# A change to a kernel

A Trainium2 kernel in raw Bass. Each change is traced through the code before it is run; then its result is given, and at the end why.

## The inputs

The reference program's inputs, by name, type and shape:

~~~text
x: float32 [6250, 64]
src: int32 [200000]
dst: int32 [200000]
edge_attr_16: float32 [200000, 16]
edge_attr_32: float32 [200000, 32]
L0_gnn_msg_w1: float32 [3, 144, 64]
L0_gnn_msg_b1: float32 [3, 64]
L0_gnn_msg_w2: float32 [3, 64, 64]
L0_gnn_msg_b2: float32 [3, 64]
L0_gnn_upd_w: float32 [3, 128, 64]
L0_gnn_upd_b: float32 [3, 64]
L1_gnn_W_f: float32 [160, 64]
L1_gnn_b_f: float32 [64]
L1_gnn_W_s: float32 [160, 64]
L1_gnn_b_s: float32 [64]
L1_gnn_gamma: float32 [64]
L1_gnn_beta: float32 [64]
L3_gnn_u: float32 [256, 64]
L3_gnn_W1: float32 [96, 128]
L3_gnn_b1: float32 [128]
L3_gnn_W2: float32 [192, 64]
L3_gnn_b2: float32 [64]
~~~

## The kernel

This version passes the check below. Parts that the changes do not touch are left out, as marked.

~~~python
from contextlib import ExitStack, contextmanager
import concourse.bass as bass
from concourse import mybir
F32 = mybir.dt.float32
I32 = mybir.dt.int32
BF16 = mybir.dt.bfloat16
FP16 = mybir.dt.float16
ALU = mybir.AluOpType
ACT = mybir.ActivationFunctionType
AX = mybir.AxisListType.X
P = 128
N = 6250
E = 200000
D = 64
E16, E32 = 16, 32
# ... lines 16 to 18 left out
NW = -(-N // P)
NPAD = NW * P
LASTW = N - (NW - 1) * P
GT = 4
GE = GT * P
RUNS = (E + (GT - 1) * NW * NW) // GT
NG = -(-(RUNS + NW * (P - 1)) // P)
NG += -NG % 8
NS = NG * GE
NRUN = NG * P
CF = E // P
TAIL = E - P * CF
OC = 8
NOCT = -(-(CF + 1) // OC)
C = NOCT * OC
LAST = CF - (NOCT - 1) * OC
assert 0 <= LAST < OC and TAIL > 0 and NOCT % 2 == 0
WB = 52
PADKEY = 60 * P
assert NW <= WB < PADKEY // P
RW = 56
SRC_F, DST_F, SRC_I, DST_I, HERE, THERE = range(6)
A16, A32 = 6, 6 + E16
# ... lines 42 to 45 left out
FILL = 114
assert (NS // P) % FILL == 0
def build(nc, x, src, dst, ea16, ea32, w1, b1, w2, b2, wu, bu, wf, bf, ws, bs, gamma, beta, v1, c1, v2, c2, out):
    ctx = ExitStack()
    def sb(name, shape, dt=F32):
        return ctx.enter_context(nc.sbuf_tensor(name, shape, dt))
    stage_sems = [[]]
    def sem(name):
        stage_sems[-1].append(nc.alloc_semaphore(name))
        return stage_sems[-1][-1]
    @contextmanager
    def new_stage():
        stage_sems.append([])
        yield
        nc.clear_and_free_semaphores(stage_sems.pop())
        nc.all_engine_barrier()
    def dram(name, shape, dt=F32):
        return nc.dram_tensor(name, shape, dt, kind="Internal").ap()
    with ctx:
        by_src = dram("by_src", [NS, RW])
# ... lines 66 to 71 stand in the diff
        iota_f = sb("iota_f", [P, P])
        iota_b = sb("iota_b", [P, P], BF16)
        ident = sb("ident", [P, P])
        ident_b = sb("ident_b", [P, P], BF16)
# ... lines 76 to 80 left out
        window_of = sb("window_of", [1, 2, 4 * P], I32)
        window_base = sb("window_base", [P, 2, 4 * P])
# ... lines 83 to 104 left out
        banks = [ctx.enter_context(nc.psum_tensor(f"bank{i}", [P, 512], F32)) for i in range(7)]
        bank_bf = ctx.enter_context(nc.psum_tensor("bank_bf", [P, 1024], BF16))
# ... lines 107 to 109 left out
        def then(dve, ins):
            vector_count[0] += 1
            ins.then_inc(vector_step, 1)
            dve.wait_ge(vector_step, vector_count[0])
        def rolling(eng, steps, width, last_lag, tick):
            lead = -(-(width + last_lag) // width)
            whole = steps // width
            def at(i, k):
                def part(lag):
                    s = i * width + (k - lag)
                    if isinstance(i, int) and not 0 <= s < steps:
                        return None
                    return (k - lag) % width, s, i * width + (k - lag + 1), i + ((k - lag) // width + 1)
# ... lines 123 to 130 left out
        def at_least(eng, s, value, scale=1):
            if isinstance(value, int) and value <= 0:
                return
            eng.wait_ge(s, value * scale)
        def by_slot(eng, steps, width, f):
            for h in range(width):
                f(h, 0)
            with eng.Fori(1, steps // width) as i:
                for h in range(width):
                    f(h, i)
            for h in range(steps % width):
                f(h, steps // width)
        order = ExitStack()
        def ob(name, shape, dt=F32):
            return order.enter_context(nc.sbuf_tensor(name, shape, dt))
# ... lines 146 to 150 left out
        hots = [ob(f"hots{k}", [P, 2 * OC, WB], BF16) for k in range(2)]
# ... lines 152 to 164 left out
        before = ob("before", [P, 4, NW])
# ... lines 166 to 171 left out
        fill = ob("fill", [P, FILL, RW])
# ... lines 173 to 187 left out
        filled, filled_dst = sem("filled"), sem("filled_dst")
# ... lines 189 to 196 left out
        with ExitStack() as stack:
# ... lines 198 to 228 left out
            def _(sp):
# ... lines 230 to 234 left out
                def spread(v):
# ... lines 236 to 271 left out
                for o in range(2):
# ... lines 273 to 278 left out
                    sp.dma_start(window_of[:, o, :], window_row[o]).then_inc(windows_out[o], 16)
                    sp.dma_start(window_base[:, o, :], base_row[o].broadcast_to([P, 4 * P])).then_inc(windows_out[o], 16)
                    sp.wait_ge(windows_out[o], 64)
            @block.scalar
# ... lines 283 to 292 stand in the diff
                then(dve, dve.memset(keys_i[0][:, CF:C], PADKEY))
                dve.memset(keys_i[1][:, CF:C], PADKEY).then_inc(keys_in, 1)
                dve.memset(place[:], 0.0)
                then(dve, dve.memset(tables[0][:], 0.0))
# ... lines 297 to 418 left out
        def sort_edges():
            rec = [ob(f"sort_rec{h}", [P, OC, RW]) for h in range(2)]
            st16 = [ob(f"st16_{h}", [P, OC, E16]) for h in range(2)]
            st32 = [ob(f"st32_{h}", [P, OC, E32]) for h in range(2)]
            slots = [ob(f"slots{h}", [P, OC], I32) for h in range(2)]
# ... lines 424 to 427 left out
            here = ob("here", [P, 4, 2])
# ... lines 429 to 444 left out
            def compared(t):
                bank, at, width = blocks[t]
                return same[bank][:, at:at + width]
            with nc.Block() as block:
                @block.sync
                def _(sp):
                    def load(h, i):
                        at_least(sp, copied[h], 4 * i)
                        cols = bass.ds((2 * i + h) * OC, OC)
                        sp.dma_start(st16[h][:], e16_c[:, cols, :]).then_inc(staged[h], 16)
                        sp.dma_start(st32[h][:], e32_c[:, cols, :]).then_inc(staged[h], 16)
# ... lines 456 to 459 left out
                    sp.dma_start(st32[h][0:TAIL, LAST, :], ea32[P * CF:, :]).then_inc(tail_in, 16)
                    sp.wait_ge(tail_in, 32)
                    cols = slice((steps - 1) * OC, (steps - 1) * OC + LAST)
                    sp.dma_start(st16[h][:, 0:LAST, :], e16_c[:, cols, :]).then_inc(staged[h], 16)
# ... lines 464 to 469 stand in the diff
                        act.activation(r[:, :, THERE], ones[:, 0:OC], ACT.Copy, scale=0.0).then_inc(s["constant"], 1)
                    act.wait_ge(s["constant"], 2)
                    def tick(part):
                        if p := part(0):
# ... lines 474 to 476 left out
                            act.activation(hots_t[h][:], bank_bf[0:2 * WB, :], ACT.Copy).then_inc(s["turned_sb"], 1)
                        if p := part(0):
# ... lines 479 to 481 left out
                            cols = bass.ds(st * OC, OC)
                            act.activation(rec[h][:, :, A16:A16 + E16], st16[h][:], ACT.Copy).then_inc(copied[h], 1)
                            act.activation(rec[h][:, :, A32:A32 + E32], st32[h][:], ACT.Copy).then_inc(copied[h], 1)
                            act.activation(rec[h][:, :, SRC_F:DST_F + 1], both_f[:, cols, :], ACT.Copy).then_inc(copied[h], 1)
# ... lines 486 to 524 left out
                def _(dve):
# ... lines 526 to 573 left out
                    def tick(part):
                        if p := part(0):
                            h, st, n, nth = p
                            at_least(dve, s["hots_turned"], n - 2)
                            at_least(dve, s["picked"], 2 * (n - 2))
                            window_hots(dve, hots[h], st * OC).then_inc(s["hots_ready"], 1)
                        if p := part(1):
                            h, st, n, nth = p
                            for u in range(2):
                                grow(n, u)
                                rank_low(h, n, u)
                                pick(h, n, u)
                                settle(h, n, nth, u)
                    rolling(dve, steps, 2, 1, tick)
                @block.tensor
                def _(pe):
                    def tick(part):
# ... lines 591 to 598 left out
                        if p := part(0):
                            h, st, n, nth = p
                            pe.wait_ge(s["turned_sb"], n)
                            for u in range(2):
# ... lines 603 to 610 left out
                                cols = hots_t[h][:, 4 * u * P:4 * (u + 1) * P]
                                for t in range(4):
                                    to, width = compared(t), (t + 1) * P
                                    pe.matmul(to, lhsT=cols[:, t * P:width], rhs=cols[:, 0:width], start=True, stop=False,
                                              skip_group_check=True)
# ... lines 616 to 620 left out
                                for c in range(4):
                                    for q in range(2):
                                        last = pe.matmul(looked[u][:, c * 2 * NW:(c + 1) * 2 * NW],
                                                         lhsT=cols[0:WB, c * P:(c + 1) * P],
                                                         rhs=tables[u][:, q, :, :].rearrange("p o w -> p (o w)"),
# ... lines 626 to 631 stand in the diff
            steps = NG // MG
            rec = [ob(f"move_rec{h}", [P, MG, GT * RW]) for h in range(W)]
            ids_i = ob("run_ids_i", [P, MG], I32)
            spare = ob("spare", [P, MG])
# ... lines 636 to 642 stand in the diff
            runs_out = by_dst.rearrange("(r j) f -> r (j f)", j=GT)
            with nc.Block() as block:
                @block.sync
                def _(sp):
                    def load(h, i):
                        at_least(sp, moved[h], 16 * MG * i)
# ... lines 649 to 654 stand in the diff
                    def write(h, i):
# ... lines 656 to 661 stand in the diff
                                out=runs_out, out_offset=bass.IndirectOffsetOnAxis(ap=target[h][:, g:g + 1], axis=0),
                                in_=rec[h][:, g, :], in_offset=None).then_inc(moved[h], 16)
                    pool.wait_ge(filled_dst, 16 * (NS // P // FILL))
                    by_slot(pool, steps, W, write)
                    for h in range(W):
                        pool.wait_ge(moved[h], 16 * MG * len(range(h, steps, W)))
                @block.vector
                def _(dve):
                    dve.wait_ge(s["ids"], 1)
                    then(dve, dve.tensor_copy(spare[:], ids_i[:]))
                    def aim(h, i):
                        n = i * W + h + 1
                        dve.wait_ge(rec_in[h], 16 * (i + 1))
                        at_least(dve, s["aimed"], n - 1)
                        at_least(dve, s["next"], n - 1)
                        dve.scalar_tensor_tensor(out=past[:], in0=rec[h][:, :, SRC_F], scalar=0.0, in1=spare[:],
                                                 op0=ALU.is_lt, op1=ALU.mult).then_inc(s["past"], 1)
                        dve.tensor_copy(here[:], rec[h][:, :, HERE].bitcast(I32)).then_inc(s["here"], 1)
                        dve.tensor_scalar(rec[h][:, :, THERE].bitcast(I32), spare[:], float(-NRUN), None,
                                          ALU.add).then_inc(s["noted"], 1)
                        dve.wait_ge(s["past"], n)
                        dve.wait_ge(s["here"], n)
# ... lines 684 to 689 stand in the diff
            sort_edges()
        with new_stage():
            move_runs()
        order.close()
        far_rows = sb("far_rows", [P, WC, 2 * D])
        NEARB = sb("NEARB", [P, NW, 3, 2 * D], BF16)
        ACC2 = sb("ACC2", [P, NW, E32 + 1])
        NEAR = sb("NEAR", [P, NW, 2 * D])
        ACC = sb("ACC", [P, NW, D])
        H = sb("H", [P, NW, D])
# ... lines 700 to 702 left out
        S = NEAR[:, :, 0:D]
# ... lines 704 to 729 left out
        def split(dve, rows, width):
            for q in range(3):
                then(dve, dve.tensor_copy(NEARB[:, :, q, 0:width], rows))
                if q < 2:
                    then(dve, dve.tensor_tensor(rows, rows, NEARB[:, :, q, 0:width], ALU.subtract))
# ... lines 735 to 737 left out
                def _(dve):
                    steps(dve)
                @block.scalar
                def _(act):
                    take_roots(act)
        def linear(name, weight, width, k_rows, near, near_width, far=None):
            staged, turned = sem(name + "_staged"), sem(name + "_turned")
            turned_in, product, taken = sem(name + "_turned_in"), sem(name + "_product"), sem(name + "_taken")
            far_ready, far_out = sem(name + "_far_ready"), sem(name + "_far_out")
# ... lines 747 to 751 left out
            with nc.Block() as block:
                @block.vector
                def _(dve):
                    def put(i, n, first):
                        if not first:
                            dve.wait_ge(turned, i)
                        dve.tensor_copy(stage[:, :, 0:D], H[:, bass.ds(i * WC, WC), :]).then_inc(staged, 1)
                        if both == 2:
                            dve.tensor_copy(stage[:, :, D:], ACC[:, bass.ds(i * WC, WC), :]).then_inc(staged, 1)
                    put(0, 1, True)
                    with dve.Fori(1, NWC) as i:
                        put(i, i + 1, False)
# ... lines 764 to 781 left out
                def _(act):
                    def go(i, n, first):
# ... lines 784 to 790 left out
                        for q, (a, b) in enumerate(parts):
                            rows = banks[2 + q][:, 0:(b - a) * width].rearrange("p (j f) -> p j f", f=width)
# ... lines 793 to 801 left out
                if far is not None:
                    @block.sync
                    def _(sp):
                        rows = far.rearrange("(w p) f -> p w f", p=P)
                        with sp.Fori(0, NWC) as i:
                            sp.wait_ge(far_ready, (i + 1) * len(parts))
                            sp.dma_start(rows[:, bass.ds(i * WC, WC), :],
                                         far_rows[:, :, 0:far_width]).then_inc(far_out, 16)
                        sp.wait_ge(far_out, 16 * NWC)
        act_mark = sb("act_mark", [P, 1])
        bn = sb("bn", [P, 3, D])
        edge = ExitStack()
        WG = 4
        W2 = 8
        def eb(name, shape, dt=F32, slots=1):
            return [edge.enter_context(nc.sbuf_tensor(f"{name}{h}", shape, dt)) for h in range(slots)]
        rec = eb("rec", [P, 2, GT, RW], F32, WG)
        far_in = eb("far_in", [P, 2 * GT, D], F32, WG)
        onehot = eb("onehot", [P, 2 * GT, P], BF16, WG)
        onehot_t = eb("onehot_t", [P, 2 * GT, P], BF16)
        key_in = eb("key_in", [P, 2 * GT, 4], BF16)
        e_flat = eb("e_flat", [P, P])
        e_t = eb("e_t", [P, P], F32, 2)
        z, = eb("z", [P, 2 * GT, D])
        zz, = eb("zz", [P, 2 * GT, D])
        zr, = eb("zr", [P, 2 * GT, D])
        zr_t, = eb("zr_t", [P, GT, P])
        biased, = eb("biased", [P, 2 * GT, D])
        v, = eb("v", [P, 2 * GT, D])
# ... lines 831 to 853 stand in the diff
                "key_ready", "onehot_ready", "e_ready", "turned", "turned_sb", "h_ps", "z_ready", "square1", "sum1",
                "var1", "root1", "relu_ready", "relu_turned", "relu_t", "v_ps", "bias_ready", "epsvar", "v_ready",
                "square2", "sum2", "var2", "root2", "rec2", "m_ready", "piece0", "rest", "piece1", "piece2", "acc_ps",
                "acc_first", "acc_added")}
            rec_in = [sem(f"rec_in{h}_l{l}") for h in range(WG)]
            far_ready = [sem(f"far_ready{h}_l{l}") for h in range(WG)]
            BE, BH, BR, BV, BA = banks[1], banks[2], banks[3], banks[4], banks[5]
            BO = bank_bf
            with nc.Block() as block:
                @block.sync
                def _(sp):
                    def load(h, i):
                        st = i * WG + h
                        at_least(sp, s["onehot_ready"], st - WG + 1)
                        at_least(sp, s["e_ready"], st - WG + 1)
                        at_least(sp, s["z_ready"], st - WG + 1)
                        sp.dma_start(rec[h][:].rearrange("p g j f -> p g (j f)"),
                                     slot_rows[0][:, bass.ds(2 * st, 2), :]).then_inc(rec_in[h], 16)
                    by_slot(sp, steps, WG, load)
                @block.gpsimd
                def _(pool):
                    def gather(h, i):
                        pool.wait_ge(rec_in[h], 16 * (i + 1))
                        at_least(pool, s["z_ready"], i * WG + h - WG + 1)
                        pool.sem_inc(turn, 1)
                        for t in range(2 * GT):
                            pool.indirect_dma_start(
                                out=far_in[h][:, t, :], out_offset=None, in_=table,
                                in_offset=bass.IndirectOffsetOnAxis(
                                    ap=rec[h][:, t // GT, t % GT, SRC_I:SRC_I + 1].bitcast(I32), axis=0),
                            ).then_inc(far_ready[h], 16)
                    by_slot(pool, steps, WG, gather)
                @block.vector
                def _(dve):
                    def tick(part):
# ... lines 889 to 1067 left out
        def arrived(eng, dma_sems, h, nth, parts=1):
            eng.wait_ge(dma_sems[h], nth * 16 * parts)
        def gate_pass():
# ... lines 1071 to 1076 left out
            BH, BA = [banks[2], banks[3]], [banks[4], banks[5]]
# ... lines 1078 to 1089 left out
            with nc.Block() as block:
                @block.sync
                def _(sp):
                    def load(h, i):
                        st = i * W2 + h
                        at_least(sp, s["onehot_ready"], st - W2 + 1)
                        at_least(sp, s["e_ready"], st - W2 + 1)
                        at_least(sp, s["z_ready"], st - W2 + 1)
                        sp.dma_start(recb[h].rearrange("p j f -> p (j f)"),
                                     slot_rows[1][:, bass.ds(st, 1), :].rearrange("p a f -> p (a f)")
                                     ).then_inc(rec_in[h], 16)
                    by_slot(sp, steps, W2, load)
                @block.gpsimd
                def _(pool):
                    def gather(h, i):
                        pool.wait_ge(rec_in[h], 16 * (i + 1))
                        at_least(pool, s["z_ready"], i * W2 + (h - 4 + 1))
                        pool.sem_inc(turn, 1)
                        for t in range(GT):
                            pool.indirect_dma_start(
                                out=far_in[h % 4][:, 2 * t:2 * t + 2, :].rearrange("p t f -> p (t f)"), out_offset=None,
                                in_=table2, in_offset=bass.IndirectOffsetOnAxis(
                                    ap=recb[h][:, t, DST_I:DST_I + 1].bitcast(I32), axis=0)).then_inc(far_ready[h], 16)
                    by_slot(pool, steps, W2, gather)
# ... lines 1114 to 1164 left out
                            dve.tensor_tensor(row, row, BA[h % 2][:, 0:D], ALU.add).then_inc(s["acc_added"], 1)
# ... lines 1166 to 1203 left out
                def _(pe):
                    def tick(part):
# ... lines 1206 to 1210 left out
                        if p := part(1):
# ... lines 1212 to 1215 left out
                            bank = BH[h % 2]
# ... lines 1217 to 1223 left out
                        if p := part(0):
                            h, st, n, nth = p
                            pe.wait_ge(s["e_ready"], n)
                            at_least(pe, s["turned_sb"], n - 2)
                            pe.transpose(BE[h % 2], e_flat[0][:], ident[:])
                            pe.wait_ge(s["onehot_ready"], n)
                            for t in range(GT):
# ... lines 1231 to 1242 stand in the diff
                def _(sp):
                    def load(h, i):
                        st = i * WG + h
                        at_least(sp, s["acc_ps"], st - WG + 1)
                        sp.dma_start(rec[h][:].rearrange("p g j f -> p g (j f)"),
                                     slot_rows[0][:, bass.ds(2 * st, 2), :]).then_inc(rec_in[h], 16)
                    by_slot(sp, steps, WG, load)
                @block.gpsimd
                def _(pool):
                    def gather(h, i):
# ... lines 1253 to 1264 stand in the diff
                    def tick(part):
                        if p := part(0):
# ... lines 1267 to 1280 stand in the diff
                                 for g in range(2)]
                            dve.wait_ge(s["acc_ps"], n)
                            for g in range(2):
                                row = ACC[:, bass.ds(w[g], 1), :].rearrange("p a f -> p (a f)")
                                mark = s["acc_added" if g else "acc_first"]
                                dve.tensor_tensor(row, row, banks[2 * (h % 2)][:, g * D:(g + 1) * D], ALU.add).then_inc(mark, 1)
                                dve.wait_ge(mark, n)
                                if with_edges:
                                    row = ACC2[:, bass.ds(w[g], 1), :].rearrange("p a f -> p (a f)")
                                    mark = s["acc2_added" if g else "acc2_first"]
                                    dve.tensor_tensor(row, row, banks[2 * (h % 2) + 1][:, g * EW:(g + 1) * EW], ALU.add).then_inc(mark, 1)
                                    dve.wait_ge(mark, n)
                    rolling(dve, steps, WG, 2, tick)
                @block.tensor
                def _(pe):
# ... lines 1296 to 1314 stand in the diff
        for l in range(LAYERS):
            with new_stage():
                linear(f"tables{l}", wtab[:, l, :], 2 * D, D, NEAR, D, table)
            def before_edges(dve, l=l):
                then(dve, dve.tensor_tensor(S, S, over(biases[:, l, :]), ALU.add))
                split(dve, S, D)
# ... lines 1321 to 1337 left out
        def before_gate(dve):
            then(dve, dve.tensor_tensor(
                NEAR[:], NEAR[:], gate_bias[:].rearrange("p k f -> p (k f)").rearrange("p (a f) -> p a f", a=1)
                .broadcast_to([P, NW, 2 * D]), ALU.add))
            split(dve, NEAR[:], 2 * D)
            then(dve, dve.memset(ACC[:], 0.0))
        node_block(before_gate)
# ... lines 1345 to 1355 stand in the diff
                for n in range(2):
                    pe.wait_ge(bn_asked, n + 1)
                    pe.matmul(banks[n][:, 0:D], lhsT=ones[:], rhs=bn[:, n, :], start=True, stop=True).then_inc(bn_done, 1)
            @block.vector
            def _(dve):
                dve.tensor_reduce(bn[:, 0, :], ACC[:].rearrange("p w f -> p f w"), AX, ALU.add).then_inc(bn_asked, 1)
# ... lines 1362 to 1366 left out
                dve.tensor_reduce(bn[:, 1, :], S.rearrange("p w f -> p f w"), AX, ALU.add).then_inc(bn_asked, 1)
                dve.wait_ge(bn_done, 2)
                then(dve, dve.tensor_scalar(bn[:, 2, :], banks[1][:, 0:D], 1.0 / N, EPS, ALU.mult, ALU.add))
                root(dve, bn[:, 2, :])
                then(dve, dve.reciprocal(bn[:, 2, :], bn[:, 2, :]))
                then(dve, dve.tensor_tensor(bn[:, 2, :], bn[:, 2, :], gb[:, 0, :], ALU.mult))
                then(dve, dve.tensor_tensor(ACC[:], ACC[:], over(bn[:, 2, :]), ALU.mult))
                then(dve, dve.tensor_tensor(ACC[:], ACC[:], over(gb[:, 1, :]), ALU.add))
# ... lines 1375 to 1405 stand in the diff
        out_done = sem("out_done")
        stage2 = sb("stage2", [P, WC, E32 + 1])
        stage2_t = sb("stage2_t", [E32 + 1, WC, P])
        acc_t = sb("acc_t", [D, WC, P])
        hidden_t = sb("hidden_t", [P, WC, P])
        HALVES = [(0, 4), (4, WC)]
        EW = E32 + 1
        with nc.Block() as block:
            @block.vector
            def _(dve):
                def put(i, n, first):
                    if not first:
                        dve.wait_ge(turned, i)
                        dve.wait_ge(turned2, i)
                    dve.tensor_copy(stage[:, :, 0:D], H[:, bass.ds(i * WC, WC), :]).then_inc(staged, 1)
                    dve.tensor_copy(stage[:, :, D:], ACC[:, bass.ds(i * WC, WC), :]).then_inc(staged, 1)
                    dve.tensor_copy(stage2[:], ACC2[:, bass.ds(i * WC, WC), :]).then_inc(staged, 1)
                    dve.wait_ge(product, n)
                    dve.tensor_tensor(S[:, bass.ds(i * WC, WC), :], X[:, bass.ds(i * WC, WC), :],
                                      banks[6][:, 0:WC * D].rearrange("p (j f) -> p j f", f=D),
                                      ALU.add).then_inc(summed, 1)
# ... lines 1427 to 1459 left out
            def _(act):
                with act.Fori(0, NWC) as i:
                    n = i + 1
                    act.wait_ge(turned, n)
                    act.wait_ge(turned2, n)
                    for q, (a, b) in enumerate(HALVES):
                        act.activation(stage_t[0:D, a:b, :].rearrange("p j f -> p (j f)"),
                                       banks[q][0:D, 0:(b - a) * P], ACT.Copy).then_inc(turned_in, 1)
                        act.activation(acc_t[:, a:b, :].rearrange("p j f -> p (j f)"),
                                       banks[q][D:P, 0:(b - a) * P], ACT.Copy).then_inc(turned_in, 1)
                        act.activation(stage2_t[:, a:b, :].rearrange("p j f -> p (j f)"),
                                       banks[2 + q][0:EW, 0:(b - a) * P], ACT.Copy).then_inc(turned_in, 1)
                    act.wait_ge(hidden, n)
                    for q, (a, b) in enumerate(HALVES):
                        act.activation(hidden_t[:, a:b, :].rearrange("p j f -> p (j f)"),
                                       banks[4 + q][:, 0:(b - a) * P], ACT.Copy).then_inc(hidden_in, 1)
            @block.sync
            def _(sp):
# ... lines 1478 to 1484 stand in the diff
def kernel(**inputs):
    import numpy as _np
    import concourse.bacc as _bacc
    from concourse import mybir as _mybir
# ... lines 1489 to 1499 left out
~~~

## The check

Each version is built for the chip and then run in the instruction-level simulator with its race detector on. The run must end, and the outputs must be finite and agree with the reference within bounds. A version can fail by a data race, a semaphore race, a deadlock, NaN or inf, wrong values, a read of memory that it has not written, or a refusal by the build. The simulator fills memory that was never written with NaN and refuses most reads of bytes that still belong to an earlier tile.

## Change 1, to the kernel above

~~~diff
--- before.py
+++ after.py
@@ -66,6 +66,8 @@
         by_dst = dram("by_dst", [2 * NS, RW])
         table = dram("table", [NPAD, D])
         table2 = dram("table2", [NPAD, 2 * D])
+        src_hots_t = dram("src_hots_t", [NG * P, GE], BF16)
+        spread = dram("spread", [NRUN, GT * 3 * D], BF16)
         base_row = [dram(f"base_row{k}", [1, 4 * P]) for k in range(2)]
         window_row = [dram(f"window_row{k}", [1, 4 * P], I32) for k in range(2)]
         X = sb("X", [P, NW, D])
@@ -283,10 +285,9 @@
             def _(act):
                 rows = NS // P
                 act.wait_ge(fill_ready, 1)
-                for target, done in ((by_src, filled), (by_dst[0:NS, :], filled_dst)):
-                    for k in range(rows // FILL):
-                        act.dma_start(target.rearrange("(p r) f -> p r f", p=P)[:, k * FILL:(k + 1) * FILL, :],
-                                      fill[:]).then_inc(done, 16)
+                for k in range(rows // FILL):
+                    act.dma_start(by_src.rearrange("(p r) f -> p r f", p=P)[:, k * FILL:(k + 1) * FILL, :],
+                                  fill[:]).then_inc(filled, 16)
                 act.wait_ge(filled, 16 * (rows // FILL))
             @block.vector
             def _(dve):
@@ -464,6 +465,9 @@
                     sp.dma_start(st32[h][:, 0:LAST, :], e32_c[:, cols, :]).then_inc(staged[h], 16)
                 @block.scalar
                 def _(act):
+                    for k in range(NS // P // FILL):
+                        act.dma_start(by_dst[0:NS, :].rearrange("(p r) f -> p r f", p=P)[:, k * FILL:(k + 1) * FILL, :],
+                                      fill[:]).then_inc(filled_dst, 16)
                     for r in rec:
                         act.activation(r[:, :, ONE], ones[:, 0:OC], ACT.Copy)
                         act.activation(r[:, :, NIL], ones[:, 0:OC], ACT.Copy, scale=0.0)
@@ -626,6 +630,15 @@
                                                          start=q == 0, stop=q == 1, skip_group_check=True)
                                 last.then_inc(s["looked"], 1)
                     rolling(pe, steps, 2, 0, tick)
+        def keys_in_window(dve, to, keys, order_, first, groups):
+            n = groups * GT
+            base = window_base[:, order_, bass.ds(first, groups)].rearrange("p (g a b) -> p g a b", a=1, b=1)
+            return dve.tensor_tensor(to[:, 0:n, :].rearrange("p (g j) c -> p g j c", g=groups), keys,
+                                     base.broadcast_to([P, groups, GT, 4]), ALU.subtract)
+        def one_hots(dve, to, key, n):
+            cols = iota_b[:].rearrange("p (a q c) -> p a q c", a=1, c=4).broadcast_to([P, n, P // 4, 4])
+            keys = key[:, 0:n, :].rearrange("p t (a c) -> p t a c", a=1).broadcast_to([P, n, P // 4, 4])
+            return dve.tensor_tensor(to[:, 0:n, :].rearrange("p t (q c) -> p t q c", c=4), cols, keys, ALU.is_equal)
         def move_runs():
             MG = 4
             W = 4
@@ -636,7 +649,13 @@
             past = ob("past", [P, MG])
             here = ob("here_f", [P, MG])
             target = [ob(f"target{h}", [P, MG], I32) for h in range(W)]
-            s = {n: sem(f"move_{n}") for n in ("ids", "past", "here", "noted", "aimed", "next")}
+            key_in = ob("move_key_in", [P, MG * GT, 4], BF16)
+            hot = [ob(f"move_hot{k}", [P, 2 * GT, P], BF16) for k in range(2)]
+            hot_t = [ob(f"move_hot_t{k}", [P, 2, GE], BF16) for k in range(2)]
+            turned = [bank_bf[:], banks[6][:].bitcast(BF16)]
+            s = {n: sem(f"move_{n}") for n in ("ids", "past", "here", "noted", "aimed", "next", "key", "hot",
+                                               "turned", "hot_t")}
+            written = [sem(f"move_written{k}") for k in range(2)]
             rec_in = [sem(f"move_rec_in{h}") for h in range(W)]
             moved = [sem(f"moved{h}") for h in range(W)]
             runs_in = by_src.rearrange("(g p j) f -> p g (j f)", p=P, j=GT)
@@ -649,6 +668,27 @@
                         sp.dma_start(rec[h][:], runs_in[:, bass.ds((i * W + h) * MG, MG), :]).then_inc(rec_in[h], 16)
                     by_slot(sp, steps, W, load)
                     block_weights(sp)
+                @block.scalar
+                def _(act):
+                    def put(k, i):
+                        act.wait_ge(s["turned"], 2 * i + k + 1)
+                        at_least(act, written[k], 16 * i)
+                        act.activation(hot_t[k][:].rearrange("p g s -> p (g s)"), turned[k], ACT.Copy).then_inc(s["hot_t"], 1)
+                        act.wait_ge(s["hot_t"], 2 * i + k + 1)
+                        act.dma_start(src_hots_t.rearrange("(g p) s -> p g s", p=P)[:, bass.ds(2 * (2 * i + k), 2), :],
+                                      hot_t[k][:]).then_inc(written[k], 16)
+                    by_slot(act, NG // 2, 2, put)
+                    for k in range(2):
+                        act.wait_ge(written[k], 16 * (NG // 4))
+                @block.tensor
+                def _(pe):
+                    def turn_hot(k, i):
+                        pe.wait_ge(s["hot"], 2 * i + k + 1)
+                        at_least(pe, s["hot_t"], 2 * i + k - 1)
+                        for t in range(2 * GT):
+                            last = pe.transpose(turned[k][:, t * P:(t + 1) * P], hot[k][:, t, :], ident_b[:])
+                        last.then_inc(s["turned"], 1)
+                    by_slot(pe, NG // 2, 2, turn_hot)
                 @block.gpsimd
                 def _(pool):
                     pool.iota(ids_i[:], pattern=[[P, MG]], base=NRUN, channel_multiplier=1).then_inc(s["ids"], 1)
@@ -656,6 +696,7 @@
                         n = i * W + h + 1
                         pool.wait_ge(s["noted"], n)
                         pool.wait_ge(s["aimed"], n)
+                        pool.wait_ge(s["key"], n)
                         pool.sem_inc(turn, 1)
                         for g in range(MG):
                             pool.indirect_dma_start(
@@ -684,6 +725,13 @@
                         dve.tensor_tensor(target[h][:], here[:], past[:], ALU.add).then_inc(s["aimed"], 1)
                         dve.wait_ge(s["noted"], n)
                         dve.tensor_scalar(spare[:], spare[:], float(MG * P), None, ALU.add).then_inc(s["next"], 1)
+                        at_least(dve, s["hot"], 2 * (n - 1))
+                        keys_in_window(dve, key_in, rec[h][:].rearrange("p g (j f) -> p g j f", j=GT)[
+                            :, :, :, SRC_F:SRC_F + 1].broadcast_to([P, MG, GT, 4]), 1, (n - 1) * MG, MG).then_inc(s["key"], 1)
+                        dve.wait_ge(s["key"], n)
+                        for k in range(2):
+                            at_least(dve, s["turned"], 2 * (n - 2) + k + 1)
+                            one_hots(dve, hot[k], key_in[:, 2 * GT * k:2 * GT * (k + 1), :], 2 * GT).then_inc(s["hot"], 1)
                     by_slot(dve, steps, W, aim)
                     centre_weights(dve)
         with new_stage():
@@ -831,23 +879,12 @@
         vv, = eb("vv", [P, 2 * GT, D])
         pieces = [eb(f"pieces{k}_", [P, 2 * GT, D], BF16)[0] for k in range(3)]
         stat = eb("stat", [P, 6, 2 * GT], F32, WG)
-        key_f32, = eb("key_f32", [P, 2 * GT])
-        hot_f32 = eb("hot_f32", [P, 2 * GT, P], F32, 2)
         slot_rows = {0: by_dst[0:NS, :].rearrange("(g p j) f -> p g (j f)", p=P, j=GT),
                      1: by_src.rearrange("(g p j) f -> p g (j f)", p=P, j=GT)}
         def per_tile(x_, n, width):
             return x_.rearrange("p (t a) -> p t a", a=1).broadcast_to([P, n, width])
         def flat(x_):
             return x_[:].rearrange("p t f -> p (t f)")
-        def keys_in_window(dve, to, keys, order_, first, groups):
-            n = groups * GT
-            base = window_base[:, order_, bass.ds(first, groups)].rearrange("p (g a b) -> p g a b", a=1, b=1)
-            return dve.tensor_tensor(to[:, 0:n, :].rearrange("p (g j) c -> p g j c", g=groups), keys,
-                                     base.broadcast_to([P, groups, GT, 4]), ALU.subtract)
-        def one_hots(dve, to, key, n):
-            cols = iota_b[:].rearrange("p (a q c) -> p a q c", a=1, c=4).broadcast_to([P, n, P // 4, 4])
-            keys = key[:, 0:n, :].rearrange("p t (a c) -> p t a c", a=1).broadcast_to([P, n, P // 4, 4])
-            return dve.tensor_tensor(to[:, 0:n, :].rearrange("p t (q c) -> p t q c", c=4), cols, keys, ALU.is_equal)
         def mpnn_pass(l):
             steps = NG // 2
             s = {n: sem(f"{n}_l{l}") for n in (
@@ -1231,12 +1268,85 @@
                                 last = pe.transpose(BO[h % 2][:, t * P:(t + 1) * P], hot[h][:, t, :], ident_b[:])
                             last.then_inc(s["turned"], 1)
                     rolling(pe, steps, W2, 5, tick)
-        def sum_pass(name, with_edges):
+        def spread_pass(name, hots_in, rows_out):
+            steps = NG // 2
+            s = {n: sem(f"{name}_spread_{n}") for n in ("expanded", "act_out", "dve_out")}
+            hot_in = [sem(f"{name}_hot_in{h}") for h in range(WG)]
+            written = [sem(f"{name}_written{h}") for h in range(WG)]
+            pairs = [banks[k][:] for k in range(7)] + [bank_bf[:].bitcast(F32)]
+            hots = src_hots_t.rearrange("(g p) s -> p g s", p=P)
+            rows = spread.rearrange("(g p) f -> p g f", p=P)
+            def pair(h, k):
+                return pairs[4 * (h % 2) + k][:, 0:6 * D]
+            def pair_out(h, k):
+                return flat(rows_out[h])[:, 6 * D * k:6 * D * (k + 1)]
+            with nc.Block() as block:
+                @block.sync
+                def _(sp):
+                    def tick(part):
+                        if p := part(3):
+                            h, st, n, nth = p
+                            sp.wait_ge(s["act_out"], 2 * n)
+                            sp.dma_start(rows[:, bass.ds(2 * st, 1), :], rows_out[h][:, 0:GT, :].rearrange(
+                                "p (a j) f -> p a (j f)", a=1)).then_inc(written[h], 16)
+                            sp.wait_ge(s["dve_out"], 2 * n)
+                            sp.dma_start(rows[:, bass.ds(2 * st + 1, 1), :], rows_out[h][:, GT:, :].rearrange(
+                                "p (a j) f -> p a (j f)", a=1)).then_inc(written[h], 16)
+                        if p := part(0):
+                            h, st, n, nth = p
+                            at_least(sp, s["expanded"], 4 * (n - WG))
+                            sp.dma_start(hots_in[h][:], hots[:, bass.ds(2 * st, 2), :]).then_inc(hot_in[h], 16)
+                    rolling(sp, steps, WG, 3, tick)
+                    for h in range(WG):
+                        sp.wait_ge(written[h], 32 * (steps // WG))
+                @block.tensor
+                def _(pe):
+                    def tick(part):
+                        if p := part(1):
+                            h, st, n, nth = p
+                            w = [pe.value_load(window_of[0:1, 1, bass.ds(2 * st + g, 1)], min_val=0, max_val=NW - 1)
+                                 for g in range(2)]
+                            arrived(pe, hot_in, h, nth)
+                            for k in range(4):
+                                if k < 2:
+                                    at_least(pe, s["act_out"], 2 * (n - 3) + k + 1)
+                                else:
+                                    at_least(pe, s["dve_out"], 2 * (n - 3) + k - 1)
+                                for i in range(2):
+                                    t = 2 * k + i
+                                    last = pe.matmul(pair(h, k)[:, 3 * D * i:3 * D * (i + 1)].rearrange("p (q f) -> p q f", q=3),
+                                                     lhsT=hots_in[h][:, t // GT, (t % GT) * P:(t % GT + 1) * P],
+                                                     rhs=NEARB[:, bass.ds(w[t // GT], 1), :, 0:D].rearrange("p a q f -> p (a q) f"),
+                                                     start=True, stop=True, skip_group_check=True)
+                                last.then_inc(s["expanded"], 1)
+                    rolling(pe, steps, WG, 1, tick)
+                @block.scalar
+                def _(act):
+                    def tick(part):
+                        if p := part(1):
+                            h, st, n, nth = p
+                            at_least(act, written[h], 32 * (nth - 1))
+                            for k in range(2):
+                                act.wait_ge(s["expanded"], 4 * (n - 1) + k + 1)
+                                act.activation(pair_out(h, k), pair(h, k), ACT.Copy).then_inc(s["act_out"], 1)
+                    rolling(act, steps, WG, 1, tick)
+                @block.vector
+                def _(dve):
+                    def tick(part):
+                        if p := part(1):
+                            h, st, n, nth = p
+                            at_least(dve, written[h], 32 * (nth - 1))
+                            for k in range(2, 4):
+                                dve.wait_ge(s["expanded"], 4 * (n - 1) + k + 1)
+                                dve.tensor_copy(pair_out(h, k), pair(h, k)).then_inc(s["dve_out"], 1)
+                    rolling(dve, steps, WG, 1, tick)
+        def sum_pass(name, with_edges, rec, onehot, key_in, rows_out, rest_e, last_e):
             steps = NG // 2
             s = {n: sem(f"{name}_{n}") for n in (
-                "key_ready", "onehot_ready", "acc_ps", "acc_first", "acc_added", "acc2_first", "acc2_added")}
+                "key_ready", "onehot_ready", "acc_ps", "acc_first", "acc_added", "acc2_first", "acc2_added",
+                "rest_e", "last_e")}
             rec_in = [sem(f"{name}_rec_in{h}") for h in range(WG)]
-            far_ready = [sem(f"{name}_far_ready{h}") for h in range(WG)]
+            rows_ready = [sem(f"{name}_rows_ready{h}") for h in range(WG)]
             EW = E32 + 1
             with nc.Block() as block:
                 @block.sync
@@ -1253,12 +1363,12 @@
                         pool.wait_ge(rec_in[h], 16 * (i + 1))
                         at_least(pool, s["acc_ps"], i * WG + h - WG + 1)
                         pool.sem_inc(turn, 1)
-                        for t in range(2 * GT):
+                        for g in range(2):
                             pool.indirect_dma_start(
-                                out=far_in[h][:, t, :], out_offset=None, in_=table,
-                                in_offset=bass.IndirectOffsetOnAxis(
-                                    ap=rec[h][:, t // GT, t % GT, SRC_I:SRC_I + 1].bitcast(I32), axis=0),
-                            ).then_inc(far_ready[h], 16)
+                                out=rows_out[h][:, g * GT:(g + 1) * GT, :].rearrange("p j f -> p (j f)"), out_offset=None,
+                                in_=spread, in_offset=bass.IndirectOffsetOnAxis(
+                                    ap=rec[h][:, g, 0, THERE:THERE + 1].bitcast(I32), axis=0),
+                            ).then_inc(rows_ready[h], 16)
                     by_slot(pool, steps, WG, gather)
                 @block.vector
                 def _(dve):
@@ -1267,14 +1377,21 @@
                             h, st, n, nth = p
                             arrived(dve, rec_in, h, nth)
                             at_least(dve, s["onehot_ready"], n - 1)
-                            base = window_base[:, 0, bass.ds(2 * st, 2)].rearrange("p (g a) -> p g a", a=1)
-                            dve.tensor_tensor(key_f32[:].rearrange("p (g j) -> p g j", g=2), rec[h][:, :, :, DST_F],
-                                              base.broadcast_to([P, 2, GT]), ALU.subtract).then_inc(s["key_ready"], 1)
+                            keys_in_window(dve, key_in[0], rec[h][:, :, :, DST_F:DST_F + 1].broadcast_to([P, 2, GT, 4]),
+                                           0, 2 * st, 2).then_inc(s["key_ready"], 1)
                             dve.wait_ge(s["key_ready"], n)
-                            at_least(dve, s["acc_ps"], n - 2)
-                            dve.tensor_tensor(hot_f32[h % 2][:], iota_f[:].rearrange("p (a n) -> p a n", a=1)
-                                              .broadcast_to([P, 2 * GT, P]), per_tile(key_f32[:], 2 * GT, P),
-                                              ALU.is_equal).then_inc(s["onehot_ready"], 1)
+                            at_least(dve, s["acc_ps"], n - WG)
+                            one_hots(dve, onehot[h], key_in[0], 2 * GT).then_inc(s["onehot_ready"], 1)
+                            if with_edges:
+                                e = rec[h][:, :, :, A32:A32 + E32]
+                                top = rec[h][:].bitcast(BF16)[:, :, :, 2 * A32 + 1:2 * (A32 + E32):2]
+                                at_least(dve, s["acc_ps"], n - 2)
+                                dve.tensor_tensor(rest_e[h % 2][:].rearrange("p (g j) f -> p g j f", g=2), e, top,
+                                                  ALU.subtract).then_inc(s["rest_e"], 1)
+                                dve.wait_ge(s["rest_e"], n)
+                                dve.tensor_tensor(last_e[h % 2][:], rest_e[h % 2][:],
+                                                  rest_e[h % 2][:].bitcast(BF16)[:, :, 1:2 * E32:2],
+                                                  ALU.subtract).then_inc(s["last_e"], 1)
                         if p := part(2):
                             h, st, n, nth = p
                             w = [dve.value_load(window_of[0:1, 0, bass.ds(2 * st + g, 1)], min_val=0, max_val=NW - 1)
@@ -1296,19 +1413,32 @@
                     def tick(part):
                         if p := part(1):
                             h, st, n, nth = p
-                            hot = hot_f32[h % 2]
+                            hot = onehot[h]
                             pe.wait_ge(s["onehot_ready"], n)
                             at_least(pe, s["acc2_added" if with_edges else "acc_added"], n - 2)
-                            arrived(pe, rec_in, h, nth)
-                            for g in range(2 if with_edges else 0):
-                                for j in range(GT):
-                                    pe.matmul(banks[2 * (h % 2) + 1][:, g * EW:(g + 1) * EW], lhsT=hot[:, g * GT + j, :],
-                                              rhs=rec[h][:, g, j, A32:A32 + EW], start=(j == 0), stop=(j == GT - 1))
-                            arrived(pe, far_ready, h, nth, 2 * GT)
+                            if with_edges:
+                                arrived(pe, rec_in, h, nth)
+                                pe.wait_ge(s["last_e"], n)
+                                first = rec[h][:].bitcast(BF16)
+                                second = rest_e[h % 2][:].bitcast(BF16)
+                                bank = banks[2 * (h % 2) + 1]
+                                for g in range(2):
+                                    for j in range(GT):
+                                        t, at = g * GT + j, g * EW
+                                        pe.matmul(bank[:, at:at + EW], lhsT=hot[:, t, :],
+                                                  rhs=first[:, g, j, 2 * A32 + 1:2 * (A32 + EW):2],
+                                                  start=(j == 0), stop=False, skip_group_check=True)
+                                        pe.matmul(bank[:, at:at + E32], lhsT=hot[:, t, :], rhs=second[:, t, 1:2 * E32:2],
+                                                  start=False, stop=False, skip_group_check=True)
+                                        pe.matmul(bank[:, at:at + E32], lhsT=hot[:, t, :], rhs=last_e[h % 2][:, t, :],
+                                                  start=False, stop=(j == GT - 1), skip_group_check=True)
+                            arrived(pe, rows_ready, h, nth, 2)
                             for g in range(2):
                                 for j in range(GT):
-                                    last = pe.matmul(banks[2 * (h % 2)][:, g * D:(g + 1) * D], lhsT=hot[:, g * GT + j, :],
-                                                     rhs=far_in[h][:, g * GT + j, :], start=(j == 0), stop=(j == GT - 1))
+                                    for q in range(3):
+                                        last = pe.matmul(banks[2 * (h % 2)][:, g * D:(g + 1) * D], lhsT=hot[:, g * GT + j, :],
+                                                         rhs=rows_out[h][:, g * GT + j, q * D:(q + 1) * D],
+                                                         start=(j == 0 and q == 0), stop=(j == GT - 1 and q == 2))
                             last.then_inc(s["acc_ps"], 1)
                     rolling(pe, steps, WG, 1, tick)
         node_block(lambda dve: norm_relu(dve, H[:], X[:]))
@@ -1345,11 +1475,7 @@
         with new_stage():
             gate_pass()
         bn_asked, bn_done = sem("bn_asked"), sem("bn_done")
-        table_ready, table_out = sem("table_ready"), sem("table_out")
-        def send_state(sp, n):
-            sp.wait_ge(table_ready, n)
-            sp.dma_start(table.rearrange("(w p) f -> p w f", p=P), H[:]).then_inc(table_out, 16)
-            sp.wait_ge(table_out, 16 * n)
+        table_out = sem("table_out")
         with nc.Block() as block:
             @block.tensor
             def _(pe):
@@ -1375,31 +1501,44 @@
                 then(dve, dve.tensor_tensor(ACC[:], ACC[:], H[:], ALU.add))
                 then(dve, dve.tensor_tensor(X[:], X[:], ACC[:], ALU.add))
                 norm_relu(dve, H[:], X[:])
-                dve.memset(ACC[:], 0.0).then_inc(table_ready, 1)
+                then(dve, dve.tensor_copy(S, H[:]))
+                split(dve, S, D)
+                then(dve, dve.memset(ACC[:], 0.0))
             @block.scalar
             def _(act):
                 take_roots(act)
-            @block.sync
-            def _(sp):
-                send_state(sp, 1)
+        edge.close()
+        sums = ExitStack()
+        def ab(name, shape, dt=F32, slots=1):
+            return [sums.enter_context(nc.sbuf_tensor(f"{name}{h}", shape, dt)) for h in range(slots)]
+        hots_in = ab("hots_in", [P, 2, GE], BF16, WG)
+        rows_out = ab("rows_out", [P, 2 * GT, 3 * D], BF16, WG)
+        rec = ab("sum_rec", [P, 2, GT, RW], F32, WG)
+        onehot = ab("sum_onehot", [P, 2 * GT, P], BF16, WG)
+        key_in = ab("sum_key_in", [P, 2 * GT, 4], BF16)
+        rest_e = ab("rest_e", [P, 2 * GT, E32], F32, 2)
+        last_e = ab("last_e", [P, 2 * GT, E32], BF16, 2)
         with new_stage():
-            sum_pass("sum", False)
+            spread_pass("sum", hots_in, rows_out)
+        with new_stage():
+            sum_pass("sum", False, rec, onehot, key_in, rows_out, rest_e, last_e)
         with nc.Block() as block:
             @block.vector
             def _(dve):
                 then(dve, dve.tensor_tensor(X[:], X[:], ACC[:], ALU.add))
                 norm_relu(dve, H[:], X[:])
                 then(dve, dve.memset(ACC2[:], 0.0))
-                dve.memset(ACC[:], 0.0).then_inc(table_ready, 1)
+                then(dve, dve.tensor_copy(S, H[:]))
+                split(dve, S, D)
+                then(dve, dve.memset(ACC[:], 0.0))
             @block.scalar
             def _(act):
                 take_roots(act)
-            @block.sync
-            def _(sp):
-                send_state(sp, 2)
         with new_stage():
-            sum_pass("last", True)
-        edge.close()
+            spread_pass("last", hots_in, rows_out)
+        with new_stage():
+            sum_pass("last", True, rec, onehot, key_in, rows_out, rest_e, last_e)
+        sums.close()
         staged, turned, turned_in = sem("out_staged"), sem("out_turned"), sem("out_turned_in")
         turned2, turned2_in = sem("out_turned2"), sem("out_turned2_in")
         hidden, hidden_in, product, summed = sem("out_hidden"), sem("out_hidden_in"), sem("out_product"), sem("out_summed")
@@ -1478,7 +1617,7 @@
                 sp.wait_ge(out_done, 1)
                 sp.dma_start(out[0:(NW - 1) * P, :].rearrange("(w p) f -> p w f", p=P), S[:, 0:NW - 1, :]).then_inc(table_out, 16)
                 sp.dma_start(out[(NW - 1) * P:, :], S[0:LASTW, NW - 1, :]).then_inc(table_out, 16)
-                sp.wait_ge(table_out, 64)
+                sp.wait_ge(table_out, 32)
 _INS = ['x', 'src', 'dst', 'edge_attr_16', 'edge_attr_32', 'L0_gnn_msg_w1', 'L0_gnn_msg_b1', 'L0_gnn_msg_w2',
         'L0_gnn_msg_b2', 'L0_gnn_upd_w', 'L0_gnn_upd_b', 'L1_gnn_W_f', 'L1_gnn_b_f', 'L1_gnn_W_s', 'L1_gnn_b_s',
         'L1_gnn_gamma', 'L1_gnn_beta', 'L3_gnn_W1', 'L3_gnn_b1', 'L3_gnn_W2', 'L3_gnn_b2']
~~~

### Trace

1. The hunks, in order.
   - DRAM `src_hots_t` [NG*P, 512] bf16 and `spread` [NRUN, 768] bf16 are added.
   - The `by_dst` fill leaves the first block's ACT stream and moves to `sort_edges`' ACT stream, still on `filled_dst`.
   - `keys_in_window` and `one_hots` move above `move_runs`.
   - `move_runs` gains `key_in`, `hot`, `hot_t`, two PSUM views (`bank_bf`, bank 6), sems key/hot/turned/hot_t, `written[2]`, an ACT stream and a PE stream, and a pool wait on `key`.
   - `key_f32` and `hot_f32` go.
   - `spread_pass` is new on all eight banks. `sum_pass` gathers from `spread` by `THERE`, with bf16 one-hots and a three-way split of e32.
   - The state sends go, `S` is split into `NEARB`, `edge.close()` comes earlier, a `sums` stack is added, and the last `table_out` wait becomes 32.

2. Sizes. RUNS = (200000+3·2401)//4 = 51800. (51800+6223)/128 rounds up to 454, so NG = 456. `NG//2` = 228, `NG//4` = 114, and NS//P = 1824 = 16·114. 228 divides by 2 and by 4 (57). `window_base` holds 512 groups, so group 455 is inside.

3. Fill move. Does anything read `by_dst` before it is filled? The pool still runs `pool.wait_ge(filled_dst, 16 * (NS // P // FILL))`, that is 256, before its first scatter, and 16 DMAs give 256. ACT passed `fill_ready` in the earlier block. `fill` lives in `order`, closed after `move_runs`. The old code also left these reads in flight past its block. Closed.

4. `move_runs`, DVE to PE. Step n fills hot indices 2(n-1)+k, groups 4(n-1)+2k. PE index m=2i+k waits hot ≥ m+1, and ACT writes groups `2*(2i+k)`: the same numbering. Step n=1 has no waits on `turned` (values -1, 0). n=2, k=0 waits turned ≥ 1, the earlier transpose of `hot[0]`. n=114, k=1 waits 226, index 225, the last user of `hot[1]`. `key_in` is rewritten after hot ≥ 2(n-1), both former readers. Closed by those waits.

5. `move_runs`, PE to ACT to DMA. PE at m waits hot_t ≥ m-1, the copy of m-2 in the same bank. ACT waits turned ≥ m+1 and written[k] ≥ 16i, covering the previous DMA from `hot_t[k]`, and waits its own `hot_t` before the DMA. The end waits 16·114 each, and each k issues 114 DMAs. PE on one bank and ACT on the other do not collide. The Trainium skill says matmuls complete in program order (TensorE page), so the increment on the eighth transpose covers the others. Output and input are both bf16; 8·128 = 1024 slots fill one bank.

6. Can `rec[h]` be reloaded while DVE still reads keys? `load` waits on `moved[h]`; the pool issues those scatters only after `pool.wait_ge(s["key"], n)`. That added wait closes it.

7. Does `THERE` name the right `spread` row? `spare` starts at NRUN + p + 128g and grows by 512; `THERE` = spare − NRUN = 128·group + p in slot 0 of the run. `spread` is viewed `(g p) f`, and `spread_pass` stores group 2st+g at partition p: row 128·group+p. `sum_pass` reads `rec[h][:, g, 0, THERE]`, slot 0 again. Gap runs in `by_dst` keep `fill`'s THERE; the lines writing `fill` are left out, so no failure can be claimed there. If that index is in range, their zero one-hots null the row. Order 1 is the `by_src` windows (`slot_rows[1]`), used for both key base and `window_of`.

8. `spread_pass` PSUM. `pair(h,k)` is bank 4(h%2)+k, 384 fp32, inside 512. Step n reuses the banks of n-2: for k<2 act_out ≥ 2(n-3)+k+1, and for k≥2 dve_out ≥ 2(n-3)+k-1, exactly the evacuation counts of step n-2. n=3, k=0 waits 1; n=3, k=2 waits dve_out 1; n=228, k=3 waits 452. Two start=True matmuls share a bank, but each finishes in one instruction and only bits are cleared (PSUM page). ACT takes k 0 and 1 (tiles 0..3), DVE k 2 and 3 (tiles 4..7), on separate banks.

9. `spread_pass` buffers. `hots_in[h]` reloads after expanded ≥ 4(n-4). `rows_out[h]` is rewritten after written[h] ≥ 32(nth-1), both DMAs of the earlier use. At tick m, SP writes m-3 before loading m; step m-3 was loaded three ticks earlier, so no cycle forms. The end waits 32·57. The stage barrier then precedes the gathers.

10. `sum_pass`. Each gather pair gives 32, matched by `arrived(..., 2)`; the next gather into the slot waits acc_ps ≥ n-4. `onehot[h]` is rewritten after acc_ps n-4, and `rest_e`/`last_e` (two slots) after n-2. Could DVE deadlock on acc_ps n-2? PE step n-2 needs last_e n-2, issued two ticks before, and acc2_added n-4, done at tick n-2. No cycle. `rec` is reloaded after acc_ps; PE had waited onehot_ready and rows_ready, and with edges also rec_in and last_e, so every reader is covered.

11. Values. The odd bf16 halves of little-endian fp32 are truncated tops; the remainder has at most 16 bits, its top 8, and the last at most 8, so `last_e` is exact in bf16. Columns 2·22+1 up to 110 by 2 give 33 values, including ONE at 54. Group 1's start clears bits after group 0 is complete, leaving its data. The ONE column never has stop=True; the PSUM page says `last_mm` has no effect, and the group check is skipped.

12. `NEARB`. `S` is copied from `H`, and `split` writes q 0..2 with waits, in a block before each spread. `ACC` is zeroed afterwards. `sums` is 8192+12288+7168+8192+64+2048+1024 = 38976 bytes, under the closed `edge` set (listed items alone exceed 45 KB). `move_runs` adds 8320 bytes on a total that cannot be formed. Rebinding `rec`, `onehot` and `key_in` follows the last call of the passes that use the old ones. `table_out` now receives two DMAs, 32.

13. Forecast. No printed line leaves an access unordered or a count unmet. The riskiest new access is the gather from `spread` by `THERE`, closed by the `noted` arithmetic and the `written` waits; residual doubt lies in the hidden fill record and SBUF total. The version is expected to pass.

Verdict before the run: it passes the check (chance of passing: 80 in 100).

### Result

The version passed the check. It also gave the right result on a Trainium2 chip.

## Why change 1 passed

A near version failed with a data race:

~~~text
RaceCondition: Single-core race (core 0)
WRITE(rest_e0) without proper synchronization with prior op READ(rest_e0) which is PE instruction #81439, but this WRITE is only synchronized with PE instructions through #81437.
Prior Instruction I-21315 :  PE Matmult out=[dt.float32@bank1_set:[[512, 128], [1, 32]]] in=[dt.bfloat16@rest_e0_set+1:[[512, 128], [2, 32]], dt.bfloat16@sum_onehot0_set:[[1024, 128], [1, 128]]] start_tensor_calc=False stop_tensor_calc=False tile_size=(128, 128) tile_position=(0, 0) 
[cut]
~~~

From that version to this one (the hunks that bear on the fault; 6 others are left out):

~~~diff
--- before.py
+++ after.py
@@ -1384,9 +1386,8 @@
                                 e = rec[h][:, :, :, A32:A32 + E32]
                                 top = rec[h][:].bitcast(BF16)[:, :, :, 2 * A32 + 1:2 * (A32 + E32):2]
-                                at_least(dve, s["last_e"], n - 2)
+                                at_least(dve, s["acc_ps"], n - 2)
                                 dve.tensor_tensor(rest_e[h % 2][:].rearrange("p (g j) f -> p g j f", g=2), e, top,
                                                   ALU.subtract).then_inc(s["rest_e"], 1)
                                 dve.wait_ge(s["rest_e"], n)
-                                at_least(dve, s["acc_ps"], n - 2)
                                 dve.tensor_tensor(last_e[h % 2][:], rest_e[h % 2][:],
                                                   rest_e[h % 2][:].bitcast(BF16)[:, :, 1:2 * E32:2],
~~~

The place that could most easily break is `rest_e[h % 2]` in `sum_pass`. It has two slots, and it is written by DVE and read by two engines. DVE reads it to form `last_e`; PE reads it as `second`, the moving operand of the edge matmuls. Step n overwrites the slot of step n-2, so the write must wait for PE's reads, not only for DVE's.

The passing version does this with `at_least(dve, s["acc_ps"], n - 2)` ahead of the `rest_e` subtract. `acc_ps` is raised by the last matmul of a step, after all edge matmuls. The Trainium skill's TensorE page states that matmuls start and complete in program order, so that increment covers every earlier read of `rest_e`, `last_e` and the one-hots.

The near version had `at_least(dve, s["last_e"], n - 2)` there, which orders only DVE's own read, and put the `acc_ps` wait after the write. Its message names exactly this pair: a WRITE of `rest_e0` against a PE read of `rest_e0`, a matmul with `sum_onehot0` into `bank1`, synchronized only "through #81437" while the read is #81439. The rule comes from the message and the code: a write must be ordered after every engine's last read. What the near version's race would do on a chip: not run.

The trace in hindsight. The forecast was right. Step 10 decided it: `rest_e`/`last_e` are rewritten after `acc_ps` n-2, and PE step n-2 can reach that count without a cycle. Recounted: NG = 456, 16 fills, 114 DMAs per `written[k]` in `move_runs`, 32·57 in `spread_pass`, 38976 bytes for `sums`; these hold. Steps 7 and 12 left two doubts on unprinted lines, the `THERE` value in `fill` and the total SBUF space in `move_runs`; the pass and the right result on the chip settle both for this input. The trace named no second fault.

To carry over. When a double-buffered scratch tile gains a reader on a second engine, check that the wait before its rewrite counts that engine's last read and stands ahead of the write, not after it.
